# A change to a kernel

A Trainium2 kernel in raw Bass. Each change is traced through the code before it is run; then its result is given, and at the end why.

## The inputs

From the reference program:

~~~python
kernel_name = 'mk_xattn_ffn_d1_seqx_r8_1ece05'
~~~

The reference program's inputs, by name, type and shape:

~~~text
x: float32 [16, 256, 128]
ctx_768: float32 [16, 64, 96]
L0_xattn_Wq: float32 [128, 128]
L0_xattn_bq: float32 [128]
L0_xattn_Wk: float32 [96, 128]
L0_xattn_bk: float32 [128]
L0_xattn_Wv: float32 [96, 128]
L0_xattn_bv: float32 [128]
L0_xattn_Wo: float32 [128, 128]
L0_xattn_bo: float32 [128]
L0_ffn_gate_w: float32 [64, 128]
L0_ffn_gate_bias: float32 [64]
L0_ffn_eg_w: float32 [64, 64, 128]
L0_ffn_eu_w: float32 [64, 64, 128]
L0_ffn_ed_w: float32 [64, 128, 64]
L0_ffn_sg_w: float32 [128, 128]
L0_ffn_su_w: float32 [128, 128]
L0_ffn_sd_w: float32 [128, 128]
~~~

## The kernel

This version passes the check below. Parts that the changes do not touch are left out, as marked.

~~~python
from contextlib import ExitStack
import numpy as np
import concourse.bass as bass
from concourse import mybir
F32 = mybir.dt.float32
BF16 = mybir.dt.bfloat16
I32 = mybir.dt.int32
U32 = mybir.dt.uint32
ALU = mybir.AluOpType
ACT = mybir.ActivationFunctionType
AX = mybir.AxisListType
P = 128
B = 16
TPB = 2
TOK = TPB * P
KV = 64
D = 128
DC = 96
NH = 16
DH = D // NH
HP = NH // 2
VW = 2 * (DH + 1)
E = 64
INTER = 64
G = 8
TG = 4
TOPK = 6
QUAD = 4
SLOTS = 4
PAGES = E + B * TOK * TOPK // P
NQ = PAGES // QUAD
PC = D + 2
FILL = B * TOK * TOPK // P // B
FIRST_FILL = PAGES % FILL
FILLS_AHEAD = 1 + (E - FIRST_FILL) // FILL + 1
NO_CODE = 1000000
SCALE = 1.0 / float(np.sqrt(DH))
EPS = 1e-5
BIG = 3.0e38
TAKEN = -1.0e38
ROUTE_STEPS = 20
PLACE_STEPS = 21
NCONST = 9
MADE = 12
def build(nc, x, ctx_rows, wq, bq, wk, bk, wv, bv, wo, bo, gate_w, gate_bias, eg, eu, ed, sg, su, sd, out, pages, results):
    with ExitStack() as ctx:
        def sb(name, shape, dt=F32):
            return ctx.enter_context(nc.sbuf_tensor(name, shape, dt))
        def ps(name, cols):
            return ctx.enter_context(nc.psum_tensor(name, [P, cols], F32))
        def sem(name):
            return ctx.enter_context(nc.semaphore(name))
        bank_s = [ps(f"bank_s{j}", 1024) for j in range(TPB)]
        bank_q = ps("bank_q", 512)
# ... lines 55 to 68 left out
        before = sb("before", [P, P])
# ... lines 70 to 90 left out
        empty = sb("empty", [P, FILL, PC])
        ctx_s = sb("ctx_s", [P, DC])
        raw_w = sb("raw_w", [P, 6, P])
        st1 = sb("st1", [P, TPB, 6])
        mv1 = sb("mv1", [P, TPB, 2])
        ve1 = sb("ve1", [P, TPB])
        rstd1 = sb("rstd1", [P, TPB])
        st2 = sb("st2", [P, TPB, 6])
# ... lines 99 to 107 left out
        v_blk = sb("v_blk", [P, HP, VW])
# ... lines 109 to 157 left out
        ctx_in, raw_in, prefilled = sem("ctx_in"), sem("raw_in"), sem("prefilled")
# ... lines 159 to 161 left out
        st1_done, mv1_done, ve1_done, rstd1_done = sem("st1_done"), sem("mv1_done"), sem("ve1_done"), sem("rstd1_done")
        st2_done, mv2_done, ve2_done, rstd2_done = sem("st2_done"), sem("mv2_done"), sem("ve2_done"), sem("rstd2_done")
        xn_ready, xb_ready, xt_done, xts_ready = sem("xn_ready"), sem("xb_ready"), sem("xt_done"), sem("xts_ready")
        qkv_done, k_ready, q_ready = sem("qkv_done"), sem("k_ready"), sem("q_ready")
        kexp_ready, vblk_ready = sem("kexp_ready"), sem("vblk_ready")
        scores_done, mx_done, shifted, p_ready = sem("scores_done"), sem("mx_done"), sem("shifted"), sem("p_ready")
        pt_done, pt_ready, pv_done = sem("pt_done"), sem("pt_ready"), sem("pv_done")
# ... lines 169 to 171 left out
        logit_done, sig_ready, route, chosen_ready = sem("logit_done"), sem("sig_ready"), sem("route"), sem("chosen_ready")
        ranks_done, ranks_ready, placed = sem("ranks_done"), sem("ranks_ready"), sem("placed")
        payload_x, code_ready, spared = sem("payload_x"), sem("code_ready"), sem("spared")
        scattered = [sem(f"scattered{t}") for t in range(TPB)]
        wgu_done, wgu_ready, wd_done, wd_ready = sem("wgu_done"), sem("wgu_ready"), sem("wd_done"), sem("wd_ready")
        page_in = [sem(f"page_in{j}") for j in range(SLOTS)]
        y_out = [sem(f"y_out{j}") for j in range(SLOTS)]
# ... lines 179 to 188 left out
        ed_v = ed.rearrange("(w e) h i -> w h e i", e=4)
        fill_v = pages[FIRST_FILL * P:PAGES * P, :].rearrange("(k p r) c -> k p (r c)", p=P, r=FILL)
        quad_v = pages.rearrange("(q g p) c -> q p g c", g=QUAD, p=P)
        ys_v = results.rearrange("(t p k) h -> p t k h", p=P, k=TOPK)
        def line(ap):
            return ap.rearrange("(a n) -> a n", a=1)
        def col(ap):
            return ap.rearrange("(p a) -> p a", a=1)
        def stages(b):
            if not isinstance(b, int):
                return True, True, True, True, True
            return b + 2 < B, b + 1 < B, 0 <= b < B, 1 <= b <= B, 2 <= b
        def phase1(body):
            for b in range(-1, 3):
                body(b)
            return range(3, B - 2), range(B - 2, B + 2)
        block = ctx.enter_context(nc.Block())
        @block.sync
        def _(sp):
            def load_ctx(b):
                for half in range(2):
                    sp.dma_start(ctx_s[half * KV:(half + 1) * KV, :], ctx_rows[bass.ds(b, 1), :, :].rearrange(
                        "a s d -> (a s) d")).then_inc(ctx_in, 16)
            def load_raw(w):
                sp.dma_start(raw_w[:, 0:2, :], eg_v[bass.ds(w, 1), :, :, :].rearrange(
                    "a p j h -> (a p) j h")).then_inc(raw_in, 16)
                sp.dma_start(raw_w[:, 2:4, :], eu_v[bass.ds(w, 1), :, :, :].rearrange(
                    "a p j h -> (a p) j h")).then_inc(raw_in, 16)
                sp.dma_start(raw_w[:, 4:6, :].rearrange("p j (e i) -> p (j e) i", e=2), ed_v[
                    bass.ds(w, 1), :, :, :].rearrange("a h e i -> (a h) e i")).then_inc(raw_in, 16)
            def prefill(k):
                sp.dma_start(fill_v[bass.ds(k, 1), :, :].rearrange("k p c -> (k p) c"),
                             empty[:, :, :].rearrange("p r c -> p (r c)")).then_inc(prefilled, 16)
            sp.dma_start(xb[:, 0:TPB, :], x_v[:, 0:TPB, :]).then_inc(x_first, 16)
            load_ctx(0)
            for dst, src in ((wq_s, wq), (wk_s, wk), (wv_s, wv), (bq_s, col(bq)), (bk_s, col(bk)), (bv_s, col(bv)), (wo_s, wo)):
                sp.dma_start(dst[:, :], src).then_inc(const_in, 16)
            for dst, src, n in ((bo_s, bo, D), (gb_s, gate_bias, E)):
                sp.dma_start(dst[:, :], line(src).to_broadcast([P, n])).then_inc(const_in, 16)
            sp.dma_start(gw_raw[:, :], gate_w).then_inc(gate_in, 16)
            sp.dma_start(xb[:, TPB:, :], x_v[:, TPB:, :]).then_inc(x_rest, 16)
            sp.dma_start(raw_w[:, 0, :], sg).then_inc(raw_in, 16)
            sp.dma_start(raw_w[:, 2, :], su).then_inc(raw_in, 16)
            sp.dma_start(raw_w[:, 4, :], sd).then_inc(raw_in, 16)
            sp.wait_ge(empty_ready, 1)
            sp.dma_start(pages[0:FIRST_FILL * P, :].rearrange("(p r) c -> p (r c)", p=P),
                         empty[:, 0:FIRST_FILL, :].rearrange("p r c -> p (r c)")).then_inc(prefilled, 16)
            for k in range(FILLS_AHEAD - 1):
                sp.wait_ge(prefilled, 16 * (k + 1))
                prefill(k)
            with sp.Fori(0, B - 1) as b:
                sp.wait_ge(prefilled, 16 * (b + FILLS_AHEAD))
                prefill(b + (FILLS_AHEAD - 1))
                sp.wait_ge(xt_done, b + 1)
                load_ctx(b + 1)
                sp.wait_ge(wd_done, b + 1)
                load_raw(b)
            sp.wait_ge(wd_done, B)
            load_raw(B - 1)
            for t in range(TPB):
                sp.wait_ge(scattered[t], 16 * TOPK * B)
            def load_quads(i, first):
                for j in range(SLOTS):
                    q = i * SLOTS + j
                    if not first:
                        sp.wait_ge(code_ready, q - SLOTS + 1)
                    sp.dma_start(pg[j][:, :, :], quad_v[bass.ds(q, 1), :, :, :].rearrange(
                        "a p g c -> (a p) g c")).then_inc(page_in[j], 16)
            load_quads(0, True)
            with sp.Fori(1, NQ // SLOTS) as i:
                load_quads(i, False)
            for j in range(SLOTS):
                sp.wait_ge(y_out[j], 16 * QUAD * NQ // SLOTS)
            sp.wait_ge(gu_done, NQ)
            def load_results(i, first):
                for j in range(SLOTS):
                    n = i * SLOTS + j
                    if not first:
                        sp.wait_ge(summed, n - SLOTS + 1)
                    sp.dma_start(ys[j], ys_v[:, bass.ds(n * 2, 2), :, :]).then_inc(ys_in[j], 16)
            load_results(0, True)
            with sp.Fori(1, B // SLOTS) as i:
                load_results(i, False)
            sp.wait_ge(out_done, 16 * B)
        @block.gpsimd
        def _(pool):
            pool.memset(ident[:, :], 0.0).then_inc(zeroed, 1)
            pool.memset(v_blk[:, :, :], 0.0).then_inc(zeroed, 1)
            pool.memset(before[:, :], 1.0).then_inc(zeroed, 1)
            pool.memset(head_mask[:, :], 1.0).then_inc(zeroed, 1)
# ... lines 279 to 288 left out
            pool.affine_select(out=head_mask[:, :], in_=head_mask[:, :], compare_op=ALU.is_ge, fill=0.0, base=0,
                               pattern=[[-DH, NH]], channel_multiplier=1).then_inc(halved, 1)
            pool.wait_ge(halved, 1)
            pool.affine_select(out=head_mask[:, :], in_=head_mask[:, :], compare_op=ALU.is_ge, fill=0.0, base=DH - 1,
                               pattern=[[DH, NH]], channel_multiplier=-1).then_inc(made, 1)
            pool.iota(iota_e[:, :], [[1, E]], base=0, channel_multiplier=0,
                      allow_small_or_imprecise_dtypes=True).then_inc(made, 1)
# ... lines 296 to 300 left out
            def rstd(n, mv_done, ve_done, rstd_done, mv, ve, r):
                pool.wait_ge(mv_done, TPB * (n + 1))
                pool.tensor_tensor(ve[:, :], mv[:, :, 1], eps_s[:, :], ALU.add).then_inc(ve_done, 1)
                pool.wait_ge(ve_done, n + 1)
                pool.tensor_tensor(r[:, :], ve[:, :], minus_half[:, :], ALU.pow).then_inc(rstd_done, 1)
            def add_biases(n):
                pool.wait_ge(xn_ready, TPB * (n + 1))
                xt = xb[:, bass.ds(TPB * n, TPB), :]
                pool.tensor_tensor(xt, xt, bias_s[:, :].unsqueeze(1).to_broadcast([P, TPB, D]), ALU.add).then_inc(xb_ready, 1)
            def expand_k(n):
                pool.wait_ge(k_ready, n + 1)
                pool.tensor_tensor(k_exp[:, :, :], k_t[:, :].unsqueeze(1).to_broadcast([P, NH, KV]),
                                   head_mask[:, :].unsqueeze(2).to_broadcast([P, NH, KV]),
                                   ALU.mult).then_inc(kexp_ready, 1)
            def wait_payload(n, t):
                if t == 0:
                    pool.wait_ge(spared, n)
                pool.wait_ge(placed, PLACE_STEPS * (TPB * n + t + 1))
                pool.wait_ge(payload_x, TPB * n + t + 1)
                pool.wait_ge(prefilled, 16 * (n + FILLS_AHEAD))
            def scatter(t):
                for k in range(TOPK):
                    pool.indirect_dma_start(out=pages[:, :], out_offset=bass.IndirectOffsetOnAxis(
                        ap=place_i[t][:, k:k + 1], axis=0), in_=payload[t][:, k, :], in_offset=None,
                        bounds_check=PAGES * P - 1, oob_is_err=False).then_inc(scattered[t], 16)
            def body(b):
                s0, s1, s2, s3, s4 = stages(b)
                if s0:
                    rstd(b + 2, mv1_done, ve1_done, rstd1_done, mv1, ve1, rstd1)
                if s3:
                    rstd(b - 1, mv2_done, ve2_done, rstd2_done, mv2, ve2, rstd2)
                if s1:
                    expand_k(b + 1)
                if s4:
                    wait_payload(b - 2, 0)
                    pool.tensor_tensor(spare[:, :], zeros[:, 0:1], zeros[:, 0:1], ALU.add).then_inc(spared, 1)
                    scatter(0)
                    wait_payload(b - 2, 1)
                if s1:
                    if isinstance(b, int) and b == -1:
                        pool.wait_ge(bias_ready, 1)
                    add_biases(b + 1)
                if s4:
                    scatter(1)
            rstd(0, mv1_done, ve1_done, rstd1_done, mv1, ve1, rstd1)
            loop, last = phase1(body)
            with pool.Fori(loop.start, loop.stop) as b:
                body(b)
            for b in last:
                body(b)
            def quads(i):
                for j in range(SLOTS):
                    q = i * SLOTS + j
                    pool.wait_ge(code_ready, q + 1)
                    pool.wait_ge(y_ready, q + 1)
                    pool.wait_ge(spared, q + B)
                    pool.tensor_tensor(spare[:, :], zeros[:, 0:1], zeros[:, 0:1], ALU.add).then_inc(spared, 1)
                    for g in range(QUAD):
                        pool.indirect_dma_start(out=results[:, :], out_offset=bass.IndirectOffsetOnAxis(
                            ap=codes[j][:, g:g + 1], axis=0), in_=y_s[j][:, g, :], in_offset=None,
                            bounds_check=B * TOK * TOPK - 1, oob_is_err=False).then_inc(y_out[j], 16)
            with pool.Fori(0, NQ // SLOTS) as i:
                quads(i)
        @block.scalar
        def _(act):
            def copy(dst, src):
                return act.activation(dst, src, ACT.Copy)
            def transposed_x(n):
                act.wait_ge(xt_done, n + 1)
                copy(xn_t[:, :], bank_q[:, 0:TOK]).then_inc(xts_ready, 1)
                copy(ctx_t[:, :], bank_q[0:DC, TOK:TOK + P]).then_inc(xts_ready, 1)
            def evacuate_qk(n):
                act.wait_ge(qkv_done, n + 1)
                act.activation(k_t[:, :], bank_q[:, TOK:TOK + KV], ACT.Identity, bias=bk_s[:, 0:1]).then_inc(k_ready, 1)
                act.activation(q_t[:, :], bank_q[:, 0:TOK], ACT.Identity, bias=bqs_s[:, 0:1], scale=SCALE).then_inc(q_ready, 1)
            def v_blocks(n):
                act.wait_ge(qkv_done, n + 1)
                act.wait_ge(pv_done, n)
                for h in range(2):
                    rows = slice(h * KV, (h + 1) * KV)
                    copy(v_blk[rows, :, h * (DH + 1):h * (DH + 1) + DH],
                         bank_q[rows, TOK + KV:TOK + KV + D].rearrange("p (a h d) -> p a h d", h=2, d=DH)[:, :, h, :]).then_inc(
                             vblk_ready, 1)
            def transposed_x2(n):
                act.wait_ge(x2t_done, n + 1)
                copy(x2_t[:, :], bank_r[:, 0:TOK]).then_inc(x2t_ready, 1)
                copy(x_all[:, bass.ds(n * TOK, TOK)], bank_r[:, 0:TOK]).then_inc(x2t_ready, 1)
            def exps(b, j):
                act.wait_ge(shifted, TPB * b + j + 1)
                act.activation(p_s[:, j, :], p_s[:, j, :], ACT.Exp).then_inc(p_ready, 1)
            def copy_pt(b, j):
                act.wait_ge(pt_done, TPB * b + j + 1)
                copy(p_t[:, j, :], bank_s[j][:, :]).then_inc(pt_ready, 1)
            def sigmoid_exp(n):
                act.wait_ge(logit_done, n + 1)
                act.activation(sig[:, :, :].rearrange("p t e -> p (t e)"), bank_r[:, TOK:TOK + TPB * E], ACT.Exp,
                               scale=-1.0).then_inc(sig_ready, 1)
            def copy_ranks(n):
                act.wait_ge(ranks_done, n + 1)
                act.wait_ge(placed, PLACE_STEPS * TPB * n)
                copy(ranks[:, :, :, :].rearrange("p a t e -> p (a t e)"), bank_r[:, 0:TOK]).then_inc(ranks_ready, 1)
            def fill_payload(n, t):
                act.wait_ge(xn2_ready, TPB * n + t + 1)
                act.wait_ge(scattered[t], 16 * TOPK * n)
                copy(payload[t][:, :, 0:D], xn2[:, t, :].unsqueeze(1).to_broadcast([P, TOPK, D])).then_inc(payload_x, 1)
            def gate_up_weights(w):
                act.wait_ge(wgu_done, w + 2)
                copy(w_gu[:, bass.ds(4 * w, 4), :].rearrange("p e (u i) -> p u e i", u=2),
                     bank_w[:, :].rearrange("p (u e i) -> p u e i", u=2, e=4)).then_inc(wgu_ready, 1)
            def down_weights(w):
                act.wait_ge(wd_done, w + 2)
                for a in range(2):
                    copy(w_d[:, bass.ds(4 * w, 4), :].rearrange("p (j a) h -> p j a h", a=2)[:, :, a, :],
                         bank_w[a * INTER:(a + 1) * INTER, 0:2 * P].rearrange("p (j h) -> p j h", j=2)).then_inc(wd_ready, 1)
            def body(b):
                s0, s1, s2, s3, s4 = stages(b)
                if s4:
                    fill_payload(b - 2, 0)
                if s2:
                    exps(b, 0)
                if s4:
                    fill_payload(b - 2, 1)
                if s1:
                    transposed_x(b + 1)
                if s2:
                    exps(b, 1)
                    copy_pt(b, 0)
                if s1:
                    evacuate_qk(b + 1)
                if s3:
                    transposed_x2(b - 1)
                if s2:
                    copy_pt(b, 1)
                if s3:
                    sigmoid_exp(b - 1)
                if s2:
                    gate_up_weights(b)
                if s2:
                    down_weights(b)
                if s1:
                    v_blocks(b + 1)
                if s2:
                    act.wait_ge(ot_done, b + 1)
                    copy(o_t[:, :], bank_o[:, 0:TOK]).then_inc(ot_ready, 1)
                if s3:
                    copy_ranks(b - 1)
            act.wait_ge(gwt_done, 1)
            copy(gw_t[:, :], bank_r[:, 0:E]).then_inc(gwt_ready, 1)
            act.wait_ge(dve_made, 4)
            act.wait_ge(const_in, 16 * NCONST)
            act.wait_ge(wgu_done, 1)
            copy(sg_t[:, :], bank_w[:, 0:P]).then_inc(wgu_ready, 1)
            copy(su_t[:, :], bank_w[:, P:2 * P]).then_inc(wgu_ready, 1)
            act.wait_ge(wd_done, 1)
            copy(sd_t[:, :], bank_w[:, 0:P]).then_inc(wd_ready, 2)
            loop, last = phase1(body)
            with act.Fori(loop.start, loop.stop) as b:
                body(b)
            for b in last:
                body(b)
            def page_x(q, j):
                act.wait_ge(pxt_done, q + 1)
                copy(pxt[j % 2][:, :], xt_ps[j % 2]).then_inc(pxt_ready, 1)
            def quads(i, first, last):
                for j in range(SLOTS):
                    q = i * SLOTS + j
                    act.wait_ge(gu_done, q + 1)
                    if not (first and j == 0):
                        act.wait_ge(h_ready, q)
                    act.activation(s_act[:, :, :], gu_ps[j % 2].rearrange("p (g u i) -> p g u i", g=QUAD, u=2)[:, :, 0, :],
# ... lines 471 to 474 left out
                    if j + 1 < SLOTS:
                        page_x(q + 1, j + 1)
                    elif not last:
                        page_x(q + 1, 0)
                    act.wait_ge(y_done, q + 1)
                    if not first:
                        act.wait_ge(y_out[j], 16 * QUAD * i)
                    copy(y_s[j][:, :, :].rearrange("p g h -> p (g h)"), bank_o[:, :]).then_inc(y_ready, 1)
            page_x(0, 0)
            quads(0, True, False)
            with act.Fori(1, NQ // SLOTS - 1) as i:
                quads(i, False, False)
            quads(NQ // SLOTS - 1, False, True)
            def store(n):
                act.wait_ge(summed, n + 1)
                act.dma_start(out_v[:, bass.ds(n * TPB, TPB), :], xb[:, bass.ds(n * TPB, TPB), :]).then_inc(out_done, 16)
            with act.Fori(0, B) as n:
                store(n)
        @block.vector
        def _(dve):
            dve.memset(empty[:, :, :], 0.0).then_inc(empty_zeroed, 1)
            dve.wait_ge(empty_zeroed, 1)
            dve.memset(empty[:, :, D:D + 1].bitcast(I32), NO_CODE).then_inc(empty_ready, 1)
            dve.wait_ge(made, MADE)
            dve.memset(v_blk[0:KV, :, DH:DH + 1], 1.0).then_inc(dve_made, 1)
            dve.memset(v_blk[KV:P, :, VW - 1:VW], 1.0).then_inc(dve_made, 1)
            dve.memset(fill[:, :], 0.0)
            dve.memset(ones_h[:, :], 1.0)
            dve.memset(next_page[1][:, :], float(E)).then_inc(dve_made, 1)
            def x_tile(i):
                return xb[:, bass.ds(i, 1), :].rearrange("p t h -> p (t h)")
            def stats(n, st, st_done):
                for t in range(TPB):
                    dve.bn_stats(st[:, t, :], x_tile(TPB * n + t)).then_inc(st_done, 1)
            def aggregate(st, mv, mv_done):
                for t in range(TPB):
                    dve.bn_aggr(mv[:, t, :], st[:, t, :]).then_inc(mv_done, 1)
            def normalize(n, dst, mv, r, r_done, ready):
                dve.wait_ge(r_done, n + 1)
                for t in range(TPB):
                    dve.tensor_scalar(dst[:, t, :], x_tile(TPB * n + t), mv[:, t, 0:1], r[:, t:t + 1],
                                      ALU.subtract, ALU.mult).then_inc(ready, 1)
            def maxima(b, j):
                dve.wait_ge(scores_done, TPB * b + j + 1)
                dve.tensor_reduce(mx[:, j, :], bank_s[j][:, :].rearrange("p (h k) -> p h k", k=KV), AX.X,
                                  ALU.max).then_inc(mx_done, 1)
            def shift(b, j):
                dve.wait_ge(mx_done, TPB * b + j + 1)
                dve.tensor_tensor(p_s[:, j, :].rearrange("p (h k) -> p h k", k=KV),
                                  bank_s[j][:, :].rearrange("p (h k) -> p h k", k=KV),
                                  mx[:, j, :].unsqueeze(2).to_broadcast([P, NH, KV]), ALU.subtract).then_inc(shifted, 1)
            def routing(n, between):
                at = [0]
                def chained(ins):
                    at[0] += 1
                    ins.then_inc(route, 1)
                def settle():
                    dve.wait_ge(route, n * ROUTE_STEPS + at[0])
                def settle_between():
                    settle()
                    if between:
                        between.pop(0)()
                flat = lambda t: t[:, :, :].rearrange("p t e -> p (t e)")
                dve.wait_ge(sig_ready, n + 1)
                chained(dve.tensor_scalar(flat(sig), flat(sig), 1.0, None, ALU.add))
                settle()
                chained(dve.reciprocal(flat(score), flat(sig)))
                settle()
                chained(dve.tensor_tensor(score[:, :, :], score[:, :, :], gb_s[:, :].unsqueeze(1).to_broadcast([P, TPB, E]), ALU.add))
                settle_between()
                chained(dve.tensor_reduce(grp[:, :, 0:G], score[:, :, :].rearrange("p t (g e) -> p t g e", g=G), AX.X, ALU.max))
                settle_between()
                for t in range(TPB):
                    chained(dve.max(grp_top[:, t, :], grp[:, t, :]))
                settle_between()
                for t in range(TPB):
                    chained(dve.match_replace(grp_rep[:, t, :], grp_top[:, t, :], grp[:, t, :], -BIG))
                settle()
                for t in range(TPB):
                    chained(dve.scalar_tensor_tensor(
                        out=msk[:, t, 0:E].rearrange("p (g e) -> p g e", g=G),
                        in0=grp_rep[:, t, 0:G].unsqueeze(2).to_broadcast([P, G, E // G]), scalar=TAKEN,
                        in1=score[:, t, :].rearrange("p (g e) -> p g e", g=G), op0=ALU.is_lt, op1=ALU.mult))
                settle_between()
                for t in range(TPB):
                    chained(dve.max(top[:, t, :], msk[:, t, :]))
                settle_between()
                for t in range(TPB):
                    chained(dve.match_replace(msk_rep[:, t, :], top[:, t, :], msk[:, t, :], -BIG))
                    chained(dve.max_index(top_at[:, t, :], top[:, t, :], msk[:, t, :]))
                chained(dve.tensor_reduce(wsum[:, :], top[:, :, 8 - TOPK:8], AX.X, ALU.add))
                settle()
                dve.tensor_scalar(chosen[:, :, :], msk_rep[:, :, 0:E], TAKEN, None, ALU.is_lt).then_inc(chosen_ready, 1)
                chained(dve.tensor_scalar(wsum[:, :], wsum[:, :], 1e-8, None, ALU.add))
                settle_between()
                dve.wait_ge(route, n * ROUTE_STEPS + at[0])
                chained(dve.reciprocal(wsum[:, :], wsum[:, :]))
                settle_between()
                dve.wait_ge(route, n * ROUTE_STEPS + at[0])
                chained(dve.tensor_tensor(w_all[:, bass.ds(TPB * n, TPB), :], top[:, :, 8 - TOPK:8],
                                          wsum[:, :].unsqueeze(2).to_broadcast([P, TPB, TOPK]), ALU.mult))
                assert at[0] == ROUTE_STEPS
            def place_steps(n, t):
                at = [0]
                def chained(ins):
                    at[0] += 1
                    ins.then_inc(placed, 1)
                def settle():
                    dve.wait_ge(placed, PLACE_STEPS * (TPB * n + t) + at[0])
                def ranks_in_page():
                    dve.wait_ge(ranks_ready, n + 1)
                    settle()
                    chained(dve.tensor_tensor(rank[:, :], ranks[:, 0, t, :], fill[:, :], ALU.add))
                    chained(dve.tensor_tensor(filled_to[:, :], ranks[:, 1, t, :], fill[:, :], ALU.add))
                def open_pages():
                    settle()
                    dve.wait_ge(scattered[t], 16 * TOPK * n)
                    chained(dve.tensor_scalar(opens[:, :], filled_to[:, :], float(P), None, ALU.is_gt))
                    chained(dve.tensor_copy(payload[t][:, :, D + 1].bitcast(U32), top_at[:, t, 8 - TOPK:8]))
                    chained(dve.tensor_copy(expert_f[t][:, :], top_at[:, t, 8 - TOPK:8]))
                    code = payload[t][:, :, D].bitcast(I32)
                    chained(dve.tensor_scalar(code, code, TOK * TOPK, None, ALU.add))
                def number_pages():
                    settle()
                    chained(dve.tensor_tensor_scan(next_page[t][:, :], opens[:, :], zeros[:, :], next_page[1 - t][:, E - 1:E],
                                                   ALU.add, ALU.add))
                    chained(dve.scalar_tensor_tensor(out=fill[:, :], in0=opens[:, :], scalar=-float(P), in1=filled_to[:, :],
                                                     op0=ALU.mult, op1=ALU.add))
                    chained(dve.scalar_tensor_tensor(out=row[:, :], in0=rank[:, :], scalar=-2.0 * P, in1=base2[:, :],
                                                     op0=ALU.add, op1=ALU.add))
                def jumps():
                    settle()
                    chained(dve.scalar_tensor_tensor(out=jump[:, :], in0=next_page[t][:, :], scalar=float(P), in1=base2[:, :],
                                                     op0=ALU.mult, op1=ALU.subtract))
                def apply_jumps():
                    settle()
                    chained(dve.scalar_tensor_tensor(out=jumped[:, :], in0=rank[:, :], scalar=float(P), in1=jump[:, :],
                                                     op0=ALU.is_ge, op1=ALU.mult))
                    chained(dve.scalar_tensor_tensor(out=move[:, :], in0=jump[:, :], scalar=float(P), in1=opens[:, :],
                                                     op0=ALU.add, op1=ALU.mult))
                def rows():
                    settle()
                    chained(dve.tensor_tensor(row[:, :], row[:, :], jumped[:, :], ALU.add))
                    chained(dve.tensor_tensor(base2[:, :], base2[:, :], move[:, :], ALU.add))
                def pick():
                    settle()
                    for k in range(TOPK):
                        chained(dve.scalar_tensor_tensor(out=picked[:, k, :], in0=iota_e[:, :],
                                                             scalar=expert_f[t][:, k:k + 1], in1=row[:, :],
                                                             op0=ALU.is_equal, op1=ALU.mult, accum_out=place[t][:, k:k + 1]))
                def to_int():
                    settle()
                    chained(dve.tensor_copy(place_i[t][:, :], place[t][:, :]))
                    assert at[0] == PLACE_STEPS
                return [ranks_in_page, open_pages, number_pages, jumps, apply_jumps, rows, pick, to_int]
            def divide_by_sum(b):
                pv = bank_o[:, 0:TPB * HP * VW].rearrange("p (h e) -> p h e", e=DH + 1)
                dve.wait_ge(pv_done, b + 1)
                dve.reciprocal(rsum[:, :], pv[:, :, DH]).then_inc(rsum_done, 1)
                dve.wait_ge(rsum_done, b + 1)
                dve.tensor_tensor(o_s[:, :, :], pv[:, :, 0:DH], rsum[:, :].unsqueeze(2).to_broadcast([P, TPB * NH, DH]),
                                  ALU.mult).then_inc(o_ready, 1)
            def body(b):
                s0, s1, s2, s3, s4 = stages(b)
                if s1:
                    dve.wait_ge(xt_done, b + 1)
                    normalize(b + 1, xn, mv1, rstd1, rstd1_done, xn_ready)
                if s3:
                    dve.wait_ge(x2_done, b)
                    stats(b - 1, st2, st2_done)
                if s0:
                    stats(b + 2, st1, st1_done)
                    dve.wait_ge(st1_done, TPB * (b + 3))
                    dve.wait_ge(xn_ready, TPB * (b + 2))
                if s3:
                    dve.wait_ge(st2_done, TPB * b)
                if s2:
                    maxima(b, 0)
                if s3:
                    aggregate(st2, mv2, mv2_done)
                if s0:
                    aggregate(st1, mv1, mv1_done)
                if s2:
                    shift(b, 0)
                    maxima(b, 1)
                    shift(b, 1)
                if s3:
                    dve.wait_ge(payload_x, TPB * (b - 1))
                    dve.wait_ge(x2t_done, b - 1)
                    normalize(b - 1, xn2, mv2, rstd2, rstd2_done, xn2_ready)
                if s4:
                    for step in place_steps(b - 2, 0):
                        step()
                steps = place_steps(b - 2, 1) if s4 else []
                for step in steps[:3]:
                    step()
                steps = steps[3:]
                if s2:
                    steps.insert(min(3, len(steps)), lambda: divide_by_sum(b))
                if s3:
                    routing(b - 1, steps)
                for step in steps:
                    step()
                if s2:
                    dve.wait_ge(wo_done, b + 1)
                    dve.wait_ge(xb_ready, b + 1)
                    xt = xb[:, bass.ds(TPB * b, TPB), :]
                    dve.tensor_tensor(xt, bank_o[:, TOK:2 * TOK].rearrange("p (t h) -> p t h", h=D), xt,
                                      ALU.add).then_inc(x2_done, 1)
            dve.wait_ge(x_first, 16)
            stats(0, st1, st1_done)
            dve.wait_ge(st1_done, TPB)
            aggregate(st1, mv1, mv1_done)
            dve.tensor_copy(before_h[:, :], before[:, :])
            dve.wait_ge(const_in, 16 * NCONST)
            dve.tensor_scalar(bqs_s[:, :], bq_s[:, :], SCALE, None, ALU.mult).then_inc(dve_made, 1)
            dve.tensor_scalar(bv_rep[:, :], wo_s[:, :], 0.0, bv_s[:, 0:1], ALU.mult, ALU.add).then_inc(bvrep_ready, 1)
            dve.wait_ge(bias_done, 1)
            dve.tensor_tensor(bias_s[:, :], bank_o[:, 0:D], bo_s[:, :], ALU.add).then_inc(bias_ready, 1)
            dve.wait_ge(x_rest, 16)
            loop, last = phase1(body)
            with dve.Fori(loop.start, loop.stop) as b:
                body(b)
            for b in last:
                body(b)
            def quads(i, first):
                for j in range(SLOTS):
                    q = i * SLOTS + j
                    dve.wait_ge(act_ready, q + 1)
                    dve.tensor_tensor(h_s[j % 2][:, :, :], gu_ps[j % 2].rearrange("p (g u i) -> p g u i", g=QUAD, u=2)[:, :, 1, :],
                                      s_act[:, :, :], ALU.mult).then_inc(h_ready, 1)
                    if not first:
                        dve.wait_ge(y_out[j], 16 * QUAD * i)
                    dve.tensor_copy(codes[j][:, :], pg[j][:, :, D].bitcast(I32)).then_inc(code_ready, 1)
# ... lines 709 to 713 left out
                    for a in range(2):
                        last = dve.tensor_copy(h_t[j % 2][:, :, :].rearrange("p (g a) t -> p g a t", a=2)[:, :, a, :],
                                               bank_q[a * INTER:(a + 1) * INTER, 0:QUAD // 2 * P].rearrange(
                                                   "p (g t) -> p g t", t=P))
                    last.then_inc(ht_ready, 1)
                dve.wait_ge(sh_done, i + 1)
                xt = xb[:, bass.ds(TPB * i, TPB), :]
                dve.tensor_tensor(xt, bank_w[:, 0:TOK].rearrange("p (t h) -> p t h", h=D), xt, ALU.add).then_inc(sh_added, 1)
            quads(0, True)
            with dve.Fori(1, NQ // SLOTS) as i:
                quads(i, False)
            dve.wait_ge(sh_added, B)
# ... lines 726 to 743 left out
        def _(pe):
            def transposes(outs, ins, done):
                for o, i in zip(outs, ins):
                    k = i.shape[0]
                    last = pe.transpose(o, i, ident[0:k, 0:k])
                last.then_inc(done, 1)
            def mm(dst, w, v):
                return pe.matmul(dst, w, v, start=True, stop=True)
            def transpose_x(n):
                pe.wait_ge(xn_ready, TPB * (n + 1))
                pe.wait_ge(ctx_in, 32 * (n + 1))
                pe.wait_ge(q_ready, n)
                pe.wait_ge(vblk_ready, 2 * n)
                transposes([bank_q[:, t * P:(t + 1) * P] for t in range(TPB)] + [bank_q[0:DC, TOK:TOK + P]],
                           [xn[:, t, :] for t in range(TPB)] + [ctx_s[:, :]], xt_done)
            def project(n):
                pe.wait_ge(xts_ready, 2 * (n + 1))
                mm(bank_q[:, 0:TOK], wq_s[:, :], xn_t[:, :])
                mm(bank_q[:, TOK:TOK + KV], wk_s[:, :], ctx_t[:, 0:KV])
                mm(bank_q[:, TOK + KV:TOK + KV + D], ctx_t[:, :], wv_s[:, :]).then_inc(qkv_done, 1)
            def transpose_x2(n):
                pe.wait_ge(xn2_ready, TPB * (n + 1))
                pe.wait_ge(ranks_ready, n)
                transposes([bank_r[:, t * P:(t + 1) * P] for t in range(TPB)], [xn2[:, t, :] for t in range(TPB)], x2t_done)
            def logits(n):
                pe.wait_ge(x2t_ready, 2 * (n + 1))
                for t in range(TPB):
                    last = mm(bank_r[:, TOK + t * E:TOK + (t + 1) * E], x2_t[:, t * P:(t + 1) * P], gw_t[:, :])
                last.then_inc(logit_done, 1)
            def count_choosers(n):
                pe.wait_ge(chosen_ready, n + 1)
                m = chosen[:, :, :].rearrange("p t e -> p (t e)")
                mm(bank_r[:, 0:TPB * E], before_h[:, :], m)
                mm(bank_r[:, TPB * E:2 * TPB * E], ones_h[:, :], m).then_inc(ranks_done, 1)
            def gate_up_weights(w, slots):
                pe.wait_ge(raw_in, 48 * (w + 1))
                pe.wait_ge(wd_ready, 2 * w)
                transposes([bank_w[:, i * P:(i + 1) * P] for i in range(len(slots))], [raw_w[:, s, :] for s in slots], wgu_done)
            def down_weights(w):
                pe.wait_ge(wgu_ready, w + 2)
                transposes([bank_w[:, i * P:(i + 1) * P] for i in range(2)], [raw_w[:, 4 + i, :] for i in range(2)], wd_done)
            def scores(b):
                pe.wait_ge(q_ready, b + 1)
                pe.wait_ge(kexp_ready, b + 1)
                for j in range(TPB):
                    pe.wait_ge(pt_ready, TPB * b)
                    for half in range(2):
                        last = mm(bank_s[j][:, half * 512:(half + 1) * 512], q_t[:, j * P:(j + 1) * P],
                                  k_exp[:, half * HP:(half + 1) * HP, :].rearrange("p h k -> p (h k)"))
                    last.then_inc(scores_done, 1)
            def transpose_p(b, j):
                pe.wait_ge(p_ready, TPB * b + j + 1)
                transposes([bank_s[j][:, a * P:(a + 1) * P] for a in range(HP)],
                           [p_s[:, j, a * P:(a + 1) * P] for a in range(HP)], pt_done)
            def values(b, j):
                pe.wait_ge(pt_ready, TPB * b + j + 1)
                for a in range(HP):
                    at = (j * HP + a) * VW
                    last = mm(bank_o[:, at:at + VW], p_t[:, j, a * P:(a + 1) * P], v_blk[:, a, :])
                return last
            def body(b):
                s0, s1, s2, s3, s4 = stages(b)
                if s1:
                    transpose_x(b + 1)
                if s2:
                    transpose_p(b, 0)
                if s1:
                    project(b + 1)
                if s2:
                    transpose_p(b, 1)
                if s3:
                    transpose_x2(b - 1)
                if s2:
                    gate_up_weights(b + 1, (0, 1, 2, 3))
                    pe.wait_ge(vblk_ready, 2 * (b + 1))
                    pe.wait_ge(x2_done, b)
                    values(b, 0)
                if s3:
                    logits(b - 1)
                if s2:
                    values(b, 1).then_inc(pv_done, 1)
                    down_weights(b + 1)
                if s1:
                    scores(b + 1)
                if s2:
                    pe.wait_ge(o_ready, b + 1)
                    o_flat = o_s[:, :, :].rearrange("p h d -> p (h d)")
                    transposes([bank_o[:, t * P:(t + 1) * P] for t in range(TPB)],
                               [o_flat[:, t * P:(t + 1) * P] for t in range(TPB)], ot_done)
                    pe.wait_ge(ot_ready, b + 1)
                    for t in range(TPB):
                        last = mm(bank_o[:, TOK + t * D:TOK + (t + 1) * D], o_t[:, t * P:(t + 1) * P], wo_s[:, :])
                    last.then_inc(wo_done, 1)
                if s3:
                    count_choosers(b - 1)
            pe.wait_ge(made, MADE)
# ... lines 840 to 844 left out
            pe.wait_ge(wgu_ready, 2)
            transposes([bank_w[:, 0:P]], [raw_w[:, 4, :]], wd_done)
            pe.wait_ge(gwt_ready, 1)
            pe.wait_ge(bias_ready, 1)
            loop, last = phase1(body)
            with pe.Fori(loop.start, loop.stop) as b:
                body(b)
            for b in last:
                body(b)
            def page_x(i, j):
                pe.wait_ge(page_in[j], 16 * (i + 1))
                transposes([xt_ps[j % 2][:, g * P:(g + 1) * P] for g in range(QUAD)], [pg[j][:, g, 0:D] for g in range(QUAD)],
                           pxt_done)
            def experts(j):
                return [nc.values_load(pg[j][0:1, g, D + 1:D + 2].bitcast(I32), engines=(mybir.EngineType.PE,), min_val=0,
                                       max_val=E - 1, skip_runtime_bounds_check_because="max_index over E experts wrote it")
                        for g in range(QUAD)]
            def gate_up(q, j, e):
                pe.wait_ge(pxt_ready, q + 1)
                for g in range(QUAD):
                    last = mm(gu_ps[j % 2][:, g * P:(g + 1) * P], pxt[j % 2][:, g * P:(g + 1) * P],
                              w_gu[:, bass.ds(e[g], 1), :].rearrange("p e i -> p (e i)"))
                last.then_inc(gu_done, 1)
            def transpose_h(q, j, first):
                pe.wait_ge(h_ready, q + 1)
                if not first:
                    pe.wait_ge(ht_ready, q)
                transposes([bank_q[:, g * P:(g + 1) * P] for g in range(QUAD // 2)],
                           [h_s[j % 2][:, 2 * g:2 * g + 2, :].rearrange("p g i -> p (g i)") for g in range(QUAD // 2)], ht_done)
            def down(q, j, e, first):
                pe.wait_ge(ht_ready, q + 1)
                if not first:
                    pe.wait_ge(y_ready, q)
                for g in range(QUAD):
                    last = mm(bank_o[:, g * D:(g + 1) * D], h_t[j % 2][:, g, :],
                              w_d[:, bass.ds(e[g], 1), :].rearrange("p e h -> p (e h)"))
                last.then_inc(y_done, 1)
# ... lines 882 to 915 left out
INPUTS = ["x", "ctx_768", "L0_xattn_Wq", "L0_xattn_bq", "L0_xattn_Wk", "L0_xattn_bk", "L0_xattn_Wv", "L0_xattn_bv",
          "L0_xattn_Wo", "L0_xattn_bo", "L0_ffn_gate_w", "L0_ffn_gate_bias", "L0_ffn_eg_w", "L0_ffn_eu_w",
          "L0_ffn_ed_w", "L0_ffn_sg_w", "L0_ffn_su_w", "L0_ffn_sd_w"]
def kernel(**inputs):
# ... lines 920 to 923 left out
    for name in INPUTS:
        a = np.ascontiguousarray(inputs[name])
        arrays[f"in_{name}"] = a
        args.append(nc.dram_tensor(f"in_{name}", a.shape, mybir.dt.from_np(a.dtype), kind="ExternalInput").ap())
    args.append(nc.dram_tensor("out_x", (B, TOK, D), F32, kind="ExternalOutput").ap())
    args.append(nc.dram_tensor("pages", (PAGES * P, PC), F32, kind="Internal").ap())
    args.append(nc.dram_tensor("results", (B * TOK * TOPK, D), F32, kind="Internal").ap())
# ... lines 931 to 933 left out
~~~

## The check

Each version is built for the chip and then run in the instruction-level simulator with its race detector on. The run must end, and the outputs must be finite and agree with the reference within bounds. A version can fail by a data race, a semaphore race, a deadlock, NaN or inf, wrong values, a read of memory that it has not written, or a refusal by the build. The simulator fills memory that was never written with NaN and refuses most reads of bytes that still belong to an earlier tile.

## Change 1, to the kernel above

~~~diff
--- before.py
+++ after.py
@@ -216,9 +216,6 @@
                     "a p j h -> (a p) j h")).then_inc(raw_in, 16)
                 sp.dma_start(raw_w[:, 4:6, :].rearrange("p j (e i) -> p (j e) i", e=2), ed_v[
                     bass.ds(w, 1), :, :, :].rearrange("a h e i -> (a h) e i")).then_inc(raw_in, 16)
-            def prefill(k):
-                sp.dma_start(fill_v[bass.ds(k, 1), :, :].rearrange("k p c -> (k p) c"),
-                             empty[:, :, :].rearrange("p r c -> p (r c)")).then_inc(prefilled, 16)
             sp.dma_start(xb[:, 0:TPB, :], x_v[:, 0:TPB, :]).then_inc(x_first, 16)
             load_ctx(0)
             for dst, src in ((wq_s, wq), (wk_s, wk), (wv_s, wv), (bq_s, col(bq)), (bk_s, col(bk)), (bv_s, col(bv)), (wo_s, wo)):
@@ -233,16 +230,22 @@
             sp.wait_ge(empty_ready, 1)
             sp.dma_start(pages[0:FIRST_FILL * P, :].rearrange("(p r) c -> p (r c)", p=P),
                          empty[:, 0:FIRST_FILL, :].rearrange("p r c -> p (r c)")).then_inc(prefilled, 16)
-            for k in range(FILLS_AHEAD - 1):
+            def prefill(k):
                 sp.wait_ge(prefilled, 16 * (k + 1))
-                prefill(k)
-            with sp.Fori(0, B - 1) as b:
-                sp.wait_ge(prefilled, 16 * (b + FILLS_AHEAD))
-                prefill(b + (FILLS_AHEAD - 1))
+                sp.dma_start(fill_v[bass.ds(k, 1), :, :].rearrange("k p c -> (k p) c"),
+                             empty[:, :, :].rearrange("p r c -> p (r c)")).then_inc(prefilled, 16)
+            def load_batch(b):
                 sp.wait_ge(xt_done, b + 1)
                 load_ctx(b + 1)
                 sp.wait_ge(wd_done, b + 1)
                 load_raw(b)
+            for b in range(2):
+                load_batch(b)
+                for k in range(4):
+                    prefill(4 * b + k)
+            with sp.Fori(2, B - 1) as b:
+                load_batch(b)
+                prefill(b + 6)
             sp.wait_ge(wd_done, B)
             load_raw(B - 1)
             for t in range(TPB):
@@ -373,14 +376,6 @@
                 act.wait_ge(qkv_done, n + 1)
                 act.activation(k_t[:, :], bank_q[:, TOK:TOK + KV], ACT.Identity, bias=bk_s[:, 0:1]).then_inc(k_ready, 1)
                 act.activation(q_t[:, :], bank_q[:, 0:TOK], ACT.Identity, bias=bqs_s[:, 0:1], scale=SCALE).then_inc(q_ready, 1)
-            def v_blocks(n):
-                act.wait_ge(qkv_done, n + 1)
-                act.wait_ge(pv_done, n)
-                for h in range(2):
-                    rows = slice(h * KV, (h + 1) * KV)
-                    copy(v_blk[rows, :, h * (DH + 1):h * (DH + 1) + DH],
-                         bank_q[rows, TOK + KV:TOK + KV + D].rearrange("p (a h d) -> p a h d", h=2, d=DH)[:, :, h, :]).then_inc(
-                             vblk_ready, 1)
             def transposed_x2(n):
                 act.wait_ge(x2t_done, n + 1)
                 copy(x2_t[:, :], bank_r[:, 0:TOK]).then_inc(x2t_ready, 1)
@@ -418,12 +413,13 @@
                     fill_payload(b - 2, 0)
                 if s2:
                     exps(b, 0)
+                if s1:
+                    transposed_x(b + 1)
+                if s2:
+                    exps(b, 1)
                 if s4:
                     fill_payload(b - 2, 1)
-                if s1:
-                    transposed_x(b + 1)
-                if s2:
-                    exps(b, 1)
+                if s2:
                     copy_pt(b, 0)
                 if s1:
                     evacuate_qk(b + 1)
@@ -437,8 +433,6 @@
                     gate_up_weights(b)
                 if s2:
                     down_weights(b)
-                if s1:
-                    v_blocks(b + 1)
                 if s2:
                     act.wait_ge(ot_done, b + 1)
                     copy(o_t[:, :], bank_o[:, 0:TOK]).then_inc(ot_ready, 1)
@@ -503,9 +497,8 @@
             dve.memset(next_page[1][:, :], float(E)).then_inc(dve_made, 1)
             def x_tile(i):
                 return xb[:, bass.ds(i, 1), :].rearrange("p t h -> p (t h)")
-            def stats(n, st, st_done):
-                for t in range(TPB):
-                    dve.bn_stats(st[:, t, :], x_tile(TPB * n + t)).then_inc(st_done, 1)
+            def stats(n, t, st, st_done):
+                dve.bn_stats(st[:, t, :], x_tile(TPB * n + t)).then_inc(st_done, 1)
             def aggregate(st, mv, mv_done):
                 for t in range(TPB):
                     dve.bn_aggr(mv[:, t, :], st[:, t, :]).then_inc(mv_done, 1)
@@ -541,7 +534,7 @@
                 chained(dve.reciprocal(flat(score), flat(sig)))
                 settle()
                 chained(dve.tensor_tensor(score[:, :, :], score[:, :, :], gb_s[:, :].unsqueeze(1).to_broadcast([P, TPB, E]), ALU.add))
-                settle_between()
+                settle()
                 chained(dve.tensor_reduce(grp[:, :, 0:G], score[:, :, :].rearrange("p t (g e) -> p t g e", g=G), AX.X, ALU.max))
                 settle_between()
                 for t in range(TPB):
@@ -566,11 +559,9 @@
                 settle()
                 dve.tensor_scalar(chosen[:, :, :], msk_rep[:, :, 0:E], TAKEN, None, ALU.is_lt).then_inc(chosen_ready, 1)
                 chained(dve.tensor_scalar(wsum[:, :], wsum[:, :], 1e-8, None, ALU.add))
-                settle_between()
-                dve.wait_ge(route, n * ROUTE_STEPS + at[0])
+                settle()
                 chained(dve.reciprocal(wsum[:, :], wsum[:, :]))
-                settle_between()
-                dve.wait_ge(route, n * ROUTE_STEPS + at[0])
+                settle()
                 chained(dve.tensor_tensor(w_all[:, bass.ds(TPB * n, TPB), :], top[:, :, 8 - TOPK:8],
                                           wsum[:, :].unsqueeze(2).to_broadcast([P, TPB, TOPK]), ALU.mult))
                 assert at[0] == ROUTE_STEPS
@@ -627,6 +618,14 @@
                     chained(dve.tensor_copy(place_i[t][:, :], place[t][:, :]))
                     assert at[0] == PLACE_STEPS
                 return [ranks_in_page, open_pages, number_pages, jumps, apply_jumps, rows, pick, to_int]
+            def v_blocks(n):
+                dve.wait_ge(qkv_done, n + 1)
+                dve.wait_ge(pv_done, n)
+                for h in range(2):
+                    rows = slice(h * KV, (h + 1) * KV)
+                    dve.tensor_copy(v_blk[rows, :, h * (DH + 1):h * (DH + 1) + DH],
+                                    bank_q[rows, TOK + KV:TOK + KV + D].rearrange("p (a h d) -> p a h d", h=2, d=DH)[
+                                        :, :, h, :]).then_inc(vblk_ready, 1)
             def divide_by_sum(b):
                 pv = bank_o[:, 0:TPB * HP * VW].rearrange("p (h e) -> p h e", e=DH + 1)
                 dve.wait_ge(pv_done, b + 1)
@@ -641,19 +640,13 @@
                     normalize(b + 1, xn, mv1, rstd1, rstd1_done, xn_ready)
                 if s3:
                     dve.wait_ge(x2_done, b)
-                    stats(b - 1, st2, st2_done)
-                if s0:
-                    stats(b + 2, st1, st1_done)
-                    dve.wait_ge(st1_done, TPB * (b + 3))
-                    dve.wait_ge(xn_ready, TPB * (b + 2))
-                if s3:
+                    for t in range(TPB):
+                        stats(b - 1, t, st2, st2_done)
                     dve.wait_ge(st2_done, TPB * b)
                 if s2:
                     maxima(b, 0)
                 if s3:
                     aggregate(st2, mv2, mv2_done)
-                if s0:
-                    aggregate(st1, mv1, mv1_done)
                 if s2:
                     shift(b, 0)
                     maxima(b, 1)
@@ -665,24 +658,31 @@
                 if s4:
                     for step in place_steps(b - 2, 0):
                         step()
-                steps = place_steps(b - 2, 1) if s4 else []
-                for step in steps[:3]:
+                    for step in place_steps(b - 2, 1):
+                        step()
+                between = [lambda: stats(b + 2, 0, st1, st1_done), lambda: stats(b + 2, 1, st1, st1_done)] if s0 else []
+                if s2:
+                    between += [lambda: divide_by_sum(b)]
+                if s1:
+                    between += [lambda: v_blocks(b + 1)]
+                if s3:
+                    routing(b - 1, between)
+                for step in between:
                     step()
-                steps = steps[3:]
-                if s2:
-                    steps.insert(min(3, len(steps)), lambda: divide_by_sum(b))
-                if s3:
-                    routing(b - 1, steps)
-                for step in steps:
-                    step()
+                if s0:
+                    dve.wait_ge(st1_done, TPB * (b + 3))
+                    dve.wait_ge(xn_ready, TPB * (b + 2))
                 if s2:
                     dve.wait_ge(wo_done, b + 1)
                     dve.wait_ge(xb_ready, b + 1)
                     xt = xb[:, bass.ds(TPB * b, TPB), :]
                     dve.tensor_tensor(xt, bank_o[:, TOK:2 * TOK].rearrange("p (t h) -> p t h", h=D), xt,
                                       ALU.add).then_inc(x2_done, 1)
+                if s0:
+                    aggregate(st1, mv1, mv1_done)
             dve.wait_ge(x_first, 16)
-            stats(0, st1, st1_done)
+            for t in range(TPB):
+                stats(0, t, st1, st1_done)
             dve.wait_ge(st1_done, TPB)
             aggregate(st1, mv1, mv1_done)
             dve.tensor_copy(before_h[:, :], before[:, :])
@@ -815,12 +815,12 @@
                     transpose_x2(b - 1)
                 if s2:
                     gate_up_weights(b + 1, (0, 1, 2, 3))
+                if s3:
+                    logits(b - 1)
+                if s2:
                     pe.wait_ge(vblk_ready, 2 * (b + 1))
                     pe.wait_ge(x2_done, b)
                     values(b, 0)
-                if s3:
-                    logits(b - 1)
-                if s2:
                     values(b, 1).then_inc(pv_done, 1)
                     down_weights(b + 1)
                 if s1:
~~~

### Trace

1. Hunks in diff order.
 - sync, `prefill`: moved, and takes its own `prefilled` wait. A new `load_batch(b)` loads `ctx_s` and `raw_w`. Trips 0 and 1 each issue four fills, and `Fori(2, B - 1)` issues fill b+6.
 - scalar: `v_blocks` removed (reads `bank_q`, writes `v_blk`, increments `vblk_ready`), and its call removed.
 - scalar body: `fill_payload(b - 2, 1)` moves after `exps(b, 1)`.
 - vector `stats`: one tile per call.
 - `routing`: three `settle_between` become `settle`, and two repeated waits go.
 - vector `v_blocks`: added with `tensor_copy`.
 - vector body: `stats(b + 2, ...)`, `divide_by_sum` and `v_blocks` go into `between`. Both `place_steps` lists run straight. `aggregate(st1, mv1, mv1_done)` moves to the end of the body.
 - tensor body: `logits(b - 1)` moves ahead of `values(b, 0)`.

2. Fill counts. PAGES = 64 + 192 = 256, FILL = 12, FIRST_FILL = 4, FILLS_AHEAD = 7, and there are (256 - 4)/12 = 21 fills. Trip 0 issues 0..3, trip 1 issues 4..7, and trips 2..14 issue 8..20. Each waits `16 * (k + 1)`, which is the first partial fill plus k fills, so only one fill is in flight at a time. Pool's last demand is 16 * (15 + 7) = 352 = 16 * 22, which is reached.

3. Can the later fills starve pool? `wait_payload(n, t)` needs fill n+5. For n = 0 that is fill 5, in trip 1, after `load_batch(1)` waits `xt_done` 2 and `wd_done` 2. Both come from tensor body 0, while pool asks in body 2. For n = 7, fill 12 is in trip 6 and needs `wd_done` 7, from tensor body 5; pool asks in body 9. For n = 15, fill 20 is in trip 14, well before body 17. The fills alone make no cycle.

4. `v_blocks` on vector: are its writes and reads legal and initialised? VectorE reads PSUM and writes SBUF, both float32, with source and destination rows in the same quadrants. The ones columns and the zeros are written before, behind `dve.wait_ge(made, MADE)`. `dve.wait_ge(pv_done, n)` guards `v_blk` against the previous `values`. `transpose_x(n)` waits `vblk_ready` 2n before overwriting `bank_q`. Data dependences hold.

5. Is there a bank conflict in `bank_q`? `evacuate_qk(n)` on scalar and `v_blocks(n)` on vector both wait only `qkv_done, n + 1`, then read the same 2 KiB bank on partitions 0..127. Previously both ran in order on scalar; now no semaphore separates them. The Trainium skill's PSUM page counts ScalarE reads against VectorE reads in one bank and quadrant as a collision on the chip. Both are reads, so no value is made stale in program order. Whether the simulator's detector counts a pair of reads cannot be settled from the printed lines. This remains a possible B, first met in body -1.

6. The moved `aggregate`: who waits on `mv1_done`? Pool's `rstd` does: `pool.wait_ge(mv_done, TPB * (n + 1))`, called first in pool's body as `rstd(b + 2, mv1_done, ...)`. The pool body is untouched. The startup aggregate gives 2, vector body -1 gives 4, body 0 gives 6, body 1 gives 8. Pool body b wants 2(b+3): 4 in body -1, 6 in body 0, 8 in body 1. So pool body b cannot pass its first line until vector body b reaches its last line.

7. Body -1, run by hand. Vector: `normalize(0, ...)` waits `rstd1_done` 1, given by pool's startup `rstd(0, ...)`. Then come the two `stats(1, ...)` and `v_blocks(0)`, which waits `qkv_done` 1. Tensor runs `transpose_x(0)`, scalar `transposed_x(0)`, and tensor `project(0)`, so that wait is met. `st1_done` 4 and `xn_ready` 2 are reached, s2 is false, and `aggregate` raises `mv1_done` to 4. Pool passes `rstd(1)`, `expand_k(0)` (giving `kexp_ready` 1) and `add_biases(0)` (giving `xb_ready` 1). Tensor finishes with `scores(0)`. No engine is stuck on semaphores here.

8. Body 0, by engine. Pool stands at `rstd(2, ...)`, waiting `mv1_done` 6; only after it comes `expand_k(1)`. Vector runs `normalize(1, ...)`, the maxima and shifts of batch 0, `stats(2, ...)`, `divide_by_sum(0)` and `v_blocks(1)`, whose `pv_done` 1 and `qkv_done` 2 can be met. It then stands at `dve.wait_ge(wo_done, b + 1)`, value 1. Its `aggregate`, which would give 6, comes after that wait.

9. Who raises `wo_done` to 1? Tensor body 0, in order: `down_weights(1)`, then `scores(b + 1)`, that is `scores(1)`, and only then the `o_s` transposes and `last.then_inc(wo_done, 1)`. `scores(1)` has `pe.wait_ge(kexp_ready, b + 1)` with b = 1, so value 2. `kexp_ready` stands at 1, and its second increment is in `expand_k(1)` on pool, behind `rstd(2)`.

10. The circle is closed: vector waits `wo_done` 1 from tensor; tensor waits `kexp_ready` 2 from pool; pool waits `mv1_done` 6 from vector. Each missing increment sits later in its own engine's program than the wait that blocks that engine. Could another instruction raise one of them? `mv1_done` is incremented only by `aggregate` with `mv1`, `kexp_ready` only in `expand_k`, `wo_done` only in the tensor body. None appears elsewhere in the printed code for this phase. In the old order `aggregate(st1, ...)` stood before `shift(b, 0)`, ahead of the `wo_done` wait, so pool was released.

11. A second circle would form in body 1. Vector's `normalize(b - 1, xn2, ...)` waits `rstd2_done` 1; pool issues that `rstd(0, mv2_done, ...)` only after `rstd(3, ...)`, which wants `mv1_done` 8 from the end of the same vector body. The fault is therefore not limited to one trip.

12. Remaining moves. `fill_payload(b - 2, 1)` needs `xn2_ready` 2(b-1) from vector body b-1, and `scattered[1]` from pool body b-1; it closes. `logits(b - 1)` before `values` needs `x2t_ready` 2b, given by scalar `transposed_x2(b - 1)`, which precedes its later waits. In `routing`, the pops still leave every chained step behind `settle`, and the remaining `between` entries run afterwards. The two `place_steps` lists keep tile order 0 then 1. The lambdas are called within the same body, so `b` is the right one.

13. Weighing. The three-engine circle in body 0 holds on every schedule, since it rests on program order and exact counts. The unordered pair of reads in `bank_q` is met a little earlier, but stops the run only if two reads count as a conflict. The certain fault ranks first: the forecast is a deadlock, with pool at `mv1_done` 6, vector at `wo_done` 1 and tensor at `kexp_ready` 2.

Verdict before the run: it deadlocks (chance of passing: 3 in 100).

### Result

The version failed with a data race.

~~~text
PsumBankConflict: PSUM bank conflict (core 0): DVE READ(bank_q) and the earlier Activation READ(bank_q) both use PSUM bank 4, partitions 0-31, and nothing orders them: the earlier instruction is Activation instruction #8 and engine DVE is only synchronized with Activation instructions through #6.
Prior Instruction I-765 : ACT Activation out=[dt.float32@q_t_set:[[256, 128], [1, 256]]] in=[dt.float32@bank_q_set:[[512, 128], [1, 256]], dt.float32@bqs_s_set:[[1, 128], [1, 1]], 0.35355339059327373, 0] func=ActivationFunctionType.Identity  update:S[q_ready]++1
Current Instruction I-1198 : DVE TensorCopy wait:S[pv_done]>=0 out=[dt.float32@v_blk_set:[[144, 64], [18, 8], [1, 8]]] in=[dt.float32@bank_q_set+320:[[512, 64], [16, 8], [1, 8]]]  update:S[vblk_ready]++1
~~~

## Trying a fix

Step 5 found it: Activation #8, I-765, reads `bank_q` into `q_t`; DVE I-1198 (`pv_done>=0`) is `v_blocks(0)`, ordered only through #6. It needs `q_ready`, raised after both scalar reads. The circles of steps 10 and 11 need pool's `rstd(b + 2)` last in its body.

~~~diff
--- before.py
+++ after.py
@@ -329,6 +329,4 @@
             def body(b):
                 s0, s1, s2, s3, s4 = stages(b)
-                if s0:
-                    rstd(b + 2, mv1_done, ve1_done, rstd1_done, mv1, ve1, rstd1)
                 if s3:
                     rstd(b - 1, mv2_done, ve2_done, rstd2_done, mv2, ve2, rstd2)
@@ -346,4 +344,6 @@
                 if s4:
                     scatter(1)
+                if s0:
+                    rstd(b + 2, mv1_done, ve1_done, rstd1_done, mv1, ve1, rstd1)
             rstd(0, mv1_done, ve1_done, rstd1_done, mv1, ve1, rstd1)
             loop, last = phase1(body)
@@ -621,4 +621,5 @@
             def v_blocks(n):
                 dve.wait_ge(qkv_done, n + 1)
+                dve.wait_ge(q_ready, n + 1)
                 dve.wait_ge(pv_done, n)
                 for h in range(2):
~~~

`q_ready` n+1 follows both scalar reads, and `evacuate_qk` waits for nothing later in that vector body. Pool now issues `rstd(b - 1)` and `expand_k(b + 1)` before it waits for the late `aggregate`; `rstd1` of batch b+2 is first needed in vector body b+1. Both circles open and every count stays. The risk is an ordering that the old pool wait supplied silently, or one in the left-out lines; it looks small. Chance of passing: 86 in 100.

The patched version passed the check.

The run confirms that the pair in `bank_q` is now ordered and that the program ends with right values; the patched version was not run on a chip. The `q_ready` wait cures the conflict and gives up the overlap of `v_blocks(0)` with the `q_t` read. For n of 1 or more it adds no order, since `pv_done` n already follows both scalar reads of batch n. Neither part of the patch, the moved `rstd(b + 2)` or the `q_ready` wait, was tested alone. "need pool's `rstd(b + 2)` last in its body" is too strong: directly after `expand_k(b + 1)` would open both circles too.

## Why change 1 failed

The rule is in the message and on the Trainium skill's PSUM page: two engines must not touch one bank and quadrant at once, reads against reads included, even at disjoint columns. Before the change both reads ran in order on scalar. A chip would be harmed whenever the two overlap: an error status and mostly wrong data. That is not run here.

The trace in hindsight. Steps 5 and 13 went wrong. Step 5 found the very pair but held that "Whether the simulator's detector counts a pair of reads cannot be settled from the printed lines", though the PSUM page, which the step itself cited, counts read against read as a collision. Two engines released by one `qkv_done` increment, with nothing between them, are unordered on every schedule, and this occurs in body -1. Step 5 also missed that this holds for n = 0 alone. For n of 1 or more, `v_blocks(n)` waits `pv_done` n, which `values(n - 1, 1)` raises after `pt_ready` 2n, and scalar raises that in `copy_pt(n - 1, 1)`, after `evacuate_qk(n)`. So "both wait only `qkv_done, n + 1`" and "no semaphore separates them" are too broad. Step 13 therefore ranked a fault of body 0 above an earlier one that was no less certain.

The circles of steps 8 to 11 recount correctly, but the failing run stopped before them, so that deadlock was never seen in a run. In the patched version `aggregate(st1, mv1, mv1_done)` stays at the end of the vector body, while pool issues `rstd(b - 1, ...)` and `expand_k(b + 1)` before it waits for that aggregate, so neither circle closes.

To carry over. When a PSUM read moves to another engine, list every access to that bank and quadrant on every other engine, the old one and reads included, and find a semaphore, direct or through a third engine, that orders each against the moved one. A wait that both engines share does not order one against the other.
